# A change to a kernel

A Trainium2 kernel in raw Bass. Each change is traced through the code before it is run; then its result is given, and at the end why.

## The inputs

From the reference program:

~~~python
kernel_name = 'mk_adaln_d4_jaxref_r8_522ac5'
~~~

The reference program's inputs, by name, type and shape:

~~~text
L0_attn_x: float32 [16, 256, 128]
L0_attn_W_in: float32 [128, 512]
L0_attn_b_in: float32 [512]
L0_attn_conv_k: float32 [4, 1, 256]
L0_attn_conv_b: float32 [256]
L0_attn_A_log: float32 [256, 16]
L0_attn_W_xp: float32 [256, 48]
L0_attn_b_xp: float32 [48]
L0_attn_W_dt: float32 [16, 256]
L0_attn_b_dt: float32 [256]
L0_attn_D_ssm: float32 [256]
L0_attn_W_out: float32 [256, 128]
L0_attn_b_out: float32 [128]
L0_ffn_w_gate: float32 [352, 128]
L0_ffn_w_up: float32 [352, 128]
L0_ffn_w_down: float32 [128, 352]
L0_c: float32 [16, 128]
L0_wmod: float32 [128, 768]
L1_attn_Wq: float32 [128, 128]
L1_attn_bq: float32 [128]
L1_attn_Wk: float32 [128, 128]
L1_attn_bk: float32 [128]
L1_attn_Wv: float32 [128, 128]
L1_attn_bv: float32 [128]
L1_attn_Wo: float32 [128, 128]
L1_attn_bo: float32 [128]
L1_attn_lq1: float32 [16, 8]
L1_attn_lk1: float32 [16, 8]
L1_attn_lq2: float32 [16, 8]
L1_attn_lk2: float32 [16, 8]
L1_attn_gn_w: float32 [16, 8]
L1_attn_gn_b: float32 [16, 8]
L1_ffn_Wqkv: float32 [6, 128, 3072]
L1_ffn_q_scale: float32 [6, 64]
L1_ffn_k_scale: float32 [6, 64]
L1_ffn_Wo: float32 [6, 1024, 128]
L1_ffn_ln_g: float32 [6, 128]
L1_ffn_ln_b: float32 [6, 128]
L1_ffn_W1: float32 [6, 128, 682]
L1_ffn_b1: float32 [6, 682]
L1_ffn_W2: float32 [6, 341, 128]
L1_ffn_b2: float32 [6, 128]
L1_c: float32 [16, 128]
L1_wmod: float32 [128, 768]
L2_attn_Wq: float32 [128, 128]
L2_attn_bq: float32 [128]
L2_attn_Wk: float32 [128, 32]
L2_attn_bk: float32 [32]
L2_attn_Wv: float32 [128, 32]
L2_attn_bv: float32 [32]
L2_attn_Wo: float32 [128, 128]
L2_attn_bo: float32 [128]
L2_ffn_router_w: float32 [128, 8]
L2_ffn_router_b: float32 [8]
L2_ffn_routed_w1: float32 [8, 128, 64]
L2_ffn_routed_w3: float32 [8, 128, 64]
L2_ffn_routed_w2: float32 [8, 64, 128]
L2_ffn_shared_w1: float32 [2, 128, 64]
L2_ffn_shared_w3: float32 [2, 128, 64]
L2_ffn_shared_w2: float32 [2, 64, 128]
L2_c: float32 [16, 128]
L2_wmod: float32 [128, 768]
L3_attn_w_q: float32 [1024, 128]
L3_attn_w_k: float32 [1024, 128]
L3_attn_w_v: float32 [1024, 128]
L3_attn_w_o: float32 [128, 1024]
L3_ffn_w1: float32 [512, 128]
L3_ffn_b1: float32 [512]
L3_ffn_w2: float32 [128, 512]
L3_ffn_b2: float32 [128]
L3_c: float32 [16, 128]
L3_wmod: float32 [128, 768]
~~~

## The kernel

This version passes the check below. Parts that the changes do not touch are left out, as marked.

~~~python
import itertools
from contextlib import ExitStack
import numpy as np
import concourse.bass as bass
from concourse import mybir
P = 128
ALU = mybir.AluOpType
ACT = mybir.ActivationFunctionType
AX = mybir.AxisListType
F32 = mybir.dt.float32
BF16 = mybir.dt.bfloat16
I32 = mybir.dt.int32
# ... lines 13 to 33 left out
    core = Core()
    core.nc, core.ctx = nc, ctx
    core.B, core.S, core.D = x_in.shape
    def sb(name, shape, dt=F32):
        return ctx.enter_context(nc.sbuf_tensor(name, shape, dt))
    core.x = sb("x", [P, core.B, core.S])
    core.mod = sb("mod", [P, LAYERS, 6, core.B])
    core.ident = sb("ident", [P, P])
    core.mean_w = sb("mean_w", [P, P])
    core.center_w = sb("center_w", [P, P])
    core.eps = sb("eps", [P, 1])
    return core
def stage_load(core, T):
    nc, B, S = core.nc, core.B, core.S
    TT = B * S // P
    with ExitStack() as ctx:
        sg = Signals(nc, ctx, "ld")
        def sb(name, shape, dt=F32):
            return ctx.enter_context(nc.sbuf_tensor(name, shape, dt))
# ... lines 53 to 72 left out
        def _(act):
# ... lines 74 to 77 left out
            nc.scalar.activation(den[:, :, :], cT[:, :, :], ACT.Exp, scale=-1.0).then_inc(sg["exp"], 1)
# ... lines 79 to 106 left out
        def _(dve):
            dve.wait_ge(sg["exp"], 1)
            nc.vector.tensor_scalar(den[:, :, :], den[:, :, :], 1.0, None, ALU.add).then_inc(sg["dve"], 1)
            dve.wait_ge(sg["dve"], 1)
            nc.vector.reciprocal(den[:, :, :], den[:, :, :]).then_inc(sg["dve"], 1)
# ... lines 112 to 120 left out
            for m in (SCALE_A, SCALE_B):
                nc.vector.tensor_scalar(core.mod[:, :, m, :], mods[:, :, m, :], 1.0, None, ALU.add)
# ... lines 123 to 130 left out
            nc.vector.tensor_scalar(gsign[:, :, :, :], gsign[:, :, :, :], -1.0, None, ALU.add).then_inc(sg["gate"], 1)
# ... lines 132 to 136 left out
    nc, B, S = core.nc, core.B, core.S
# ... lines 138 to 140 left out
        sg = Signals(nc, ctx, "st")
# ... lines 142 to 179 left out
class AdaNorm:
    def __init__(self, core, ctx, sg, layer, shift, scale, buffers=None):
        nc = core.nc
        self.core, self.sg, self.layer, self.shift, self.scale = core, sg, layer, shift, scale
# ... lines 184 to 194 left out
        sg, core = self.sg, self.core
# ... lines 196 to 206 left out
    def act(self, act):
        nc, sg, core = self.core.nc, self.sg, self.core
        act.preload_act_table_set(LOG_EXP)
        for n in range(self.items + 1):
# ... lines 211 to 215 left out
            if n >= 1:
# ... lines 217 to 222 left out
                nc.scalar.activation(self.rstd[:, m % 4, :], self.rstd[:, m % 4, :], ACT.Exp, scale=-0.5).then_inc(sg["ln_rstd"], 1)
    def dve(self, dve, between=lambda n: None):
        nc, sg, core = self.core.nc, self.sg, self.core
        between(0)
        for m in range(self.items):
# ... lines 228 to 232 left out
            for b in (2 * m, 2 * m + 1):
                last = nc.vector.tensor_scalar(self.h[:, b, :], self.h[:, b, :], core.mod[:, self.layer, self.scale, b:b + 1],
                                               core.mod[:, self.layer, self.shift, b:b + 1], ALU.mult, ALU.add)
            last.then_inc(sg["h"], 1)
def add_residual(core, sg, dve, n, tmp, b, layer, gate):
    xb = core.x[:, bass.ds(b, 1), :].rearrange("p b s -> p (b s)")
    return core.nc.vector.scalar_tensor_tensor(out=xb, in0=tmp, scalar=core.mod[:, layer, gate, bass.ds(b, 1)],
                                               in1=xb, op0=ALU.mult, op1=ALU.add)
# ... lines 241 to 245 left out
class SmallHeads:
    H, DH = 16, 8
    def __init__(self, core, ctx, sg, name, causal, v_cols):
        nc, S = core.nc, core.S
        self.core, self.sg, self.causal, self.v_cols = core, sg, causal, v_cols
        def sb(n, shape, dt=F32):
            return ctx.enter_context(nc.sbuf_tensor(f"{name}_{n}", shape, dt))
# ... lines 253 to 268 left out
        self.blocks = [(qt, kt) for qt in range(2) for kt in range(2) if not (causal and kt > qt)]
# ... lines 270 to 275 left out
        sg, nc = self.sg, self.core.nc
# ... lines 277 to 283 left out
    def pe(self, pe, n, j):
        sg, H = self.sg, self.H
# ... lines 286 to 296 left out
        def turn(h):
            pe.wait_ge(sg["exp"], H * n + h + 1)
            wait(pe, sg["probT"], H * n + h - 1)
            for qt, kt in self.blocks:
# ... lines 301 to 303 left out
        def values(h):
# ... lines 305 to 307 left out
            for qt in range(2):
                kts = [kt for a, kt in self.blocks if a == qt]
# ... lines 310 to 321 left out
        nc, sg, H = self.core.nc, self.sg, self.H
# ... lines 323 to 345 left out
        nc, sg, H = self.core.nc, self.sg, self.H
# ... lines 347 to 356 left out
    def dve_out(self, dve, n, j, recip, out):
        nc, sg, H = self.core.nc, self.sg, self.H
        dve.wait_ge(sg["exp"], H * (n + 1))
        nc.vector.reciprocal(recip, self.total[:, j, :, :]).then_inc(sg["recip"], 1)
# ... lines 361 to 367 left out
def shape_constants(T):
    f32 = np.float32
    out = {}
    S, DH, H = T["L0_attn_x"].shape[1], 8, 16
# ... lines 372 to 390 left out
    twice = lambda low, high: low + np.roll(high, DH, axis=-1)
# ... lines 392 to 414 left out
    DIM, WIN = 64, 32
    half = np.arange(0, DIM, 2, dtype=f32)
    inv_freq = (f32(1.0) / f32(10000.0) ** (half / f32(DIM))).astype(f32)
    tok = np.arange(S, dtype=f32)
    ang = (tok[:, None] * inv_freq[None]).astype(f32).astype(np.float64)
    base = ((half + f32(0.4 * DIM)) / f32(1.4 * DIM)).astype(np.float64)
# ... lines 421 to 462 left out
def stage_binary_ffn(core, T):
    nc, B, S = core.nc, core.B, core.S
# ... lines 465 to 467 left out
    with ExitStack() as ctx:
        sg = Signals(nc, ctx, "bf")
        def sb(name, shape, dt=F32):
            return ctx.enter_context(nc.sbuf_tensor("bf_" + name, shape, dt))
# ... lines 472 to 481 left out
        tmp = sb("tmp", [P, 2, W])
        ps_w = psum("ps_w", [P, 2, HT, P])
        ps_h = psum("ps_h", [P, HT, W])
        ps_o = psum("ps_o", [P, 2, W])
        items = B // 2
        block = ctx.enter_context(nc.Block())
        @block.sync
        def _(sp):
            sp.dma_start(raw[:, 0, :, :], T["L3_ffn_w1"].rearrange("(t p) d -> p t d", p=P)).then_inc(sg["w_in"], 16)
            sp.dma_start(raw[:, 1, :, :].rearrange("p t c -> p (t c)"), T["L3_ffn_w2"]).then_inc(sg["w_in"], 16)
            with nc.allow_non_contiguous_dma("biases"):
                sp.dma_start(b1[:, :], T["L3_ffn_b1"].rearrange("(t p) -> p t", p=P)).then_inc(sg["b_in"], 16)
                sp.dma_start(b2[:, :], T["L3_ffn_b2"].rearrange("(p a) -> p a", a=1)).then_inc(sg["b_in"], 16)
        @block.tensor
        def _(pe):
            pe.wait_ge(sg["w_bin"], 1)
            for k in range(2):
                for t in range(HT):
                    last = pe.transpose(ps_w[:, k, t, :], raw[:, k, t, :], core.ident[:, :])
            last.then_inc(sg["w_turned"], 1)
            pe.wait_ge(sg["wT"], 1)
            ln.pe(pe)
            pe.wait_ge(sg["ln_normed"], items)
            pe.wait_ge(sg["h"], items)
            def item(n, j):
                for t in range(HT):
                    if t == 0:
                        wait(pe, sg["gelu"], HT * n)
                    pe.matmul(ps_h[:, t, :], wT[:, 0, t, :], ln.h[:, bass.ds(2 * n, 2), :].rearrange("p b s -> p (b s)"),
                              start=True, stop=True).then_inc(sg["hidden"], 1)
                wait(pe, sg["biased"], n - 1)
                for t in range(HT):
                    pe.wait_ge(sg["gelu"], HT * n + t + 1)
                    last = pe.matmul(ps_o[:, j, :], wT[:, 1, t, :], hid[:, j, t, :], start=(t == 0), stop=(t == HT - 1))
                last.then_inc(sg["out"], 1)
            pairs(pe, items, item)
        @block.scalar
        def _(act):
            act.wait_ge(sg["w_in"], 32)
            for t in range(HT):
                nc.scalar.activation(size[:, 0, t, :], raw[:, 0, t, :], ACT.Abs, accum_out=alpha[:, t:t + 1])
            nc.scalar.activation(size[:, 1, :, :], raw[:, 1, :, :], ACT.Abs, accum_out=alpha[:, HT:HT + 1]).then_inc(sg["alpha"], 1)
            act.wait_ge(sg["alpha"], 1)
            nc.scalar.activation(size[:, :, :, :], raw[:, :, :, :], ACT.Sign).then_inc(sg["sign"], 1)
            ln.act(act)
            act.wait_ge(sg["b_in"], 32)
            def item(n, j):
                wait(act, sg["out"], n - 1)
                for t in range(HT):
                    act.wait_ge(sg["hidden"], HT * n + t + 1)
                    nc.scalar.activation(hid[:, j, t, :], ps_h[:, t, :], ACT.Gelu, bias=b1[:, t:t + 1]).then_inc(sg["gelu"], 1)
                act.wait_ge(sg["out"], n + 1)
                wait(act, sg["added"], n - 1)
                nc.scalar.activation(tmp[:, j, :], ps_o[:, j, :], ACT.Identity, bias=b2[:, 0:1]).then_inc(sg["biased"], 1)
            pairs(act, items, item)
        @block.vector
        def _(dve):
            dve.wait_ge(sg["alpha"], 1)
            nc.vector.tensor_scalar(alpha[:, 0:HT], alpha[:, 0:HT], 1.0 / P, None, ALU.mult)
            nc.vector.tensor_scalar(alpha[:, HT:HT + 1], alpha[:, HT:HT + 1], 1.0 / H, None, ALU.mult).then_inc(sg["bin"], 1)
            dve.wait_ge(sg["bin"], 1)
            dve.wait_ge(sg["sign"], 1)
            for t in range(HT):
                nc.vector.scalar_tensor_tensor(out=size[:, 0, t, :], in0=size[:, 0, t, :], scalar=alpha[:, t:t + 1],
                                               in1=raw[:, 0, t, :], op0=ALU.mult, op1=ALU.subtract)
            nc.vector.scalar_tensor_tensor(out=size[:, 1, :, :].rearrange("p a b -> p (a b)"),
                                           in0=size[:, 1, :, :].rearrange("p a b -> p (a b)"), scalar=alpha[:, HT:HT + 1],
                                           in1=raw[:, 1, :, :].rearrange("p a b -> p (a b)"), op0=ALU.mult,
                                           op1=ALU.subtract).then_inc(sg["bin"], 1)
            dve.wait_ge(sg["bin"], 2)
            nc.vector.tensor_tensor(raw[:, :, :, :].rearrange("p a b c -> p (a b c)"),
                                    raw[:, :, :, :].rearrange("p a b c -> p (a b c)"),
                                    size[:, :, :, :].rearrange("p a b c -> p (a b c)"), ALU.add).then_inc(sg["w_bin"], 1)
            dve.wait_ge(sg["w_turned"], 1)
            nc.vector.tensor_copy(wT[:, :, :, :], ps_w[:, :, :, :]).then_inc(sg["wT"], 1)
            ln.dve(dve)
            def item(n, j):
                dve.wait_ge(sg["biased"], n + 1)
                for k in range(2):
                    last = add_residual(core, sg, dve, n, tmp[:, j, k * S:(k + 1) * S], 2 * n + k, 3, GATE_B)
# ... lines 562 to 568 stand in the diff
        self.scale = sb(name + "_scale", [P, blocks, 1])
        self.half = sb(name + "_half", [P, blocks, 1])
# ... lines 571 to 576 stand in the diff
        act.wait_ge(ready, n + 1)
        wait(act, sg[name + "_done"], n)
        nc.scalar.activation(self.mag[:, :, :], src, ACT.Abs).then_inc(sg[name + "_mag"], 1)
        nc.scalar.activation(self.sign[:, :, :], src, ACT.Sign).then_inc(sg[name + "_sign"], 1)
    def pool(self, pool, n):
        sg, name = self.sg, self.name
        pool.wait_ge(sg[name + "_sign"], n + 1)
        pool.wait_ge(sg[name + "_half"], n + 1)
        pool.tensor_tensor(self.sign[:, :, :], self.sign[:, :, :], self.half[:, :, :].to_broadcast([P, self.blocks, 16]),
                           ALU.mult).then_inc(sg[name + "_signed"], 1)
    def dve(self, dve, n, src, dst, read=0):
        nc, sg, name, shape = self.nc, self.sg, self.name, [P, self.blocks, 16]
        def flat(t):
            return t[:, :, :].rearrange("p a b -> p (a b)")
        step = [0]
        def done(ins):
            step[0] += 1
            ins.then_inc(sg[name + "_step"], 1)
            dve.wait_ge(sg[name + "_step"], self.STEPS * n + step[0])
        done(nc.vector.tensor_reduce(self.amax[:, :, 0], src, AX.X, ALU.max, apply_absolute_value=True))
# ... lines 597 to 621 stand in the diff
        nc.vector.tensor_tensor(dst, self.level[:, :, :], self.sign[:, :, :], ALU.mult).then_inc(sg[name + "_done"], 1)
        yield
def stage_fp4_ffn(core, T):
    nc, B, S = core.nc, core.B, core.S
    I = T["L0_ffn_w_gate"].shape[0]
    IT = (I + P - 1) // P
    IB = I // 16
    DB = P // 16
    rows = [min(P, I - t * P) for t in range(IT)]
    with ExitStack() as ctx:
        sg = Signals(nc, ctx, "fp")
        def sb(name, shape, dt=F32):
            return ctx.enter_context(nc.sbuf_tensor("fp_" + name, shape, dt))
        def psum(name, shape, dt=F32):
            return ctx.enter_context(nc.psum_tensor("fp_" + name, shape, dt))
        ln = AdaNorm(core, ctx, sg, 0, SHIFT_B, SCALE_B)
        WB = 2 * IT * DB + IB
        qw = Quantizer(core, sb, sg, "qw", WB)
        qx = Quantizer(core, sb, sg, "qx", 2 * DB)
        qh = Quantizer(core, sb, sg, "qh", 2 * IB)
        wraw = sb("wraw", [P, WB, 16])
        wgu = sb("wgu", [P, 2, I])
        wd = sb("wd", [P, IT, P])
        h_tok = sb("h_tok", [P, 2 * DB, 16])
        hq = sb("hq", [P, 2, P])
        hqT = sb("hqT", [P, 2, P])
        gate = sb("gate", [P, 2, I])
        hid = sb("hid", [P, 2, I])
        hidq = sb("hidq", [P, 2, I])
        hidT = sb("hidT", [P, IT, S])
        h_fixed = sb("h_fixed", [P, 2, S])
        ps_a = psum("ps_a", [P, 512])
        ps_b = psum("ps_b", [P, 512])
        ps_g = psum("ps_g", [P, 2, 512])
        ps_u = psum("ps_u", [P, 2, 512])
        ps_t = psum("ps_t", [P, 512])
        ps_o = psum("ps_o", [P, 512])
        flat = "p a b -> p (a b)"
        blocked = "p t (a b) -> p (t a) b"
        down = wraw[:, 2 * IT * DB:WB, :].rearrange(flat)
        block = ctx.enter_context(nc.Block())
        @block.sync
        def _(sp):
            sp.wait_ge(sg["w_zero"], 1)
            for k, name in enumerate(("L0_ffn_w_gate", "L0_ffn_w_up")):
                for t in range(IT):
                    c = (k * IT + t) * DB
                    sp.dma_start(wraw[0:rows[t], c:c + DB, :].rearrange(flat), T[name][t * P:t * P + rows[t], :]).then_inc(sg["w_in"], 16)
            sp.dma_start(wraw[:, 2 * IT * DB:WB, :].rearrange(flat), T["L0_ffn_w_down"]).then_inc(sg["w_in"], 16)
        def run(eng, first, item):
            first()
            pairs(eng, B - 2, item)
            item(B - 2, 0, nxt=1)
            item(B - 1, 1, nxt=0)
        def fresh(n):
            return isinstance(n, int) and n == 0
        @block.gpsimd
        def _(pool):
            pool.memset(wraw[:, :, :], 0.0).then_inc(sg["w_zero"], 1)
            pool.wait_ge(sg["w_in"], 16 * (2 * IT + 1))
            pool.sem_inc(sg["w_ready"], 1)
            def fixed(n, j):
                wait(pool, sg["h_turned"], n - 1)
                pool.tensor_copy(h_fixed[:, j, :], ln.h[:, bass.ds(n, 1), :].rearrange("p b s -> p (b s)")).then_inc(sg["h_fixed"], 1)
            def first():
                qw.pool(pool, 0)
                pool.wait_ge(sg["h"], B // 2)
                fixed(0, 0)
                fixed(1, 1)
                qx.pool(pool, 0)
            def item(n, j, nxt=2):
                if nxt == 2:
                    fixed(n + 2, j)
                if nxt:
                    qx.pool(pool, n + 1)
                qh.pool(pool, n)
            run(pool, first, item)
        @block.tensor
        def _(pe):
            def turn_h(n, j):
# ... lines 702 to 706 left out
            def turn_weights():
                pe.wait_ge(sg["qw_done"], 1)
                m = 0
                for k in range(2):
                    for t in range(IT):
                        wait(pe, sg["wT"], m - 1)
                        src = wraw[:, (k * IT + t) * DB:(k * IT + t + 1) * DB, :].rearrange(flat)
# ... lines 714 to 762 left out
        def _(act):
            def tokens(n):
                act.wait_ge(sg["h_turned"], n + 1)
                wait(act, sg["qx_done"], n)
                act.copy(h_tok[:, :, :].rearrange(flat), ps_a[:, 0:S]).then_inc(sg["h_tok"], 1)
# ... lines 768 to 779 left out
            def gates(n):
                act.wait_ge(sg["qx_taken"], n + 1)
                wait(act, sg["up"], n)
                act.copy(hqT[:, :, :].rearrange(flat), ps_b[:, 0:S]).then_inc(sg["hqT"], 1)
# ... lines 784 to 849 left out
def stage_gqa_attention(core, T):
    nc, B, S = core.nc, core.B, core.S
    H, DH, R, K, TOP = 16, 8, 4, 32, 16
    PAIRS, GROUPS = H // 2 * B, H // R * B
    ITEM = H // 2
    SLOTS = ITEM * (B + 4)
    with ExitStack() as ctx:
        sg = Signals(nc, ctx, "gq")
        def sb(name, shape, dt=F32):
            return ctx.enter_context(nc.sbuf_tensor("gq_" + name, shape, dt))
# ... lines 860 to 905 left out
        def _(pool):
# ... lines 907 to 915 left out
            def key(G):
# ... lines 917 to 923 left out
                pool.tensor_tensor(k[:, n % 2, g, :], raw[:, 0, :], raw[:, 1, :], ALU.add).then_inc(sg["k_in"], 1)
            def hide(p):
                pool.wait_ge(sg["exp"], p + 1)
                for side in range(2):
                    blocks = prob[:, p // 2 % 2, 2 * (p % 2) + side, :].rearrange("p (a q) -> p a q", q=P)[:, 0:3:2, :]
                    last = pool.affine_select(out=blocks, in_=blocks, compare_op=ALU.is_ge, fill=0.0,
# ... lines 930 to 938 left out
        def _(pe):
# ... lines 940 to 1028 left out
            for slot in range(SLOTS):
# ... lines 1030 to 1048 left out
                for half in range(2):
                    for side in range(2):
                        if first is not None:
                            scores(first, side, half)
                    for side in range(2):
                        if second is not None:
                            scores_turned(second, side, half)
# ... lines 1056 to 1103 left out
        def _(dve):
# ... lines 1105 to 1107 left out
            def query(u):
# ... lines 1109 to 1112 left out
                for s in range(2):
                    last = nc.vector.scalar_tensor_tensor(out=q[:, n % 2, g + s, :], in0=ps_p[:, s, :], scalar=qbias[:, g + s:g + s + 1],
                                                          in1=rope[:, 0, :], op0=ALU.add, op1=ALU.mult)
                last.then_inc(sg["q_in"], 1)
            def values_in(n):
# ... lines 1118 to 1120 left out
                for t in range(2):
                    last = nc.vector.tensor_tensor(v[:, n % 2, t, :, 0:DH], ps_i[:, t, 0:32].rearrange("p (h d) -> p h d", h=4),
                                                   bv[:, :].rearrange("p (h d) -> p h d", h=4), ALU.add)
                last.then_inc(sg["v_in"], 1)
            def maxima(p):
# ... lines 1126 to 1131 left out
                for side in range(2):
                    c = 32 * (2 * (p % 2) + side) + TOP
                    for qt in range(2):
                        last = nc.vector.tensor_tensor_reduce(
                            out=masked[:, side, qt, P * (1 - qt):S], in0=ps_s[:, side, qt, 0:P * (qt + 1)], in1=mask[:, P * (1 - qt):S],
                            scale=1.0, scalar=-3e38, op0=ALU.add, op1=ALU.max,
                            accum_out=nmax[:, G % 2, qt, c:c + 1]).then_inc(sg["row_max"], 1)
            def shift(G):
                j, g = G // 4 % 2, G % 4
                dve.wait_ge(sg["max_turned"], G + 1)
                nc.vector.tensor_tensor(q[:, j, g, :], q[:, j, g, :], ps_x[:, 0, :], ALU.add).then_inc(sg["q_shifted"], 1)
            def normalise(G):
# ... lines 1144 to 1148 left out
                nc.vector.reciprocal(recip[:, G % 2, :, :], turned[:, :, :, DH]).then_inc(sg["recip"], 1)
# ... lines 1150 to 1172 left out
def stage_diff_attention(core, T):
    nc, B, S = core.nc, core.B, core.S
    H, DH, R, K = 16, 8, 4, 32
    PAIRS, GROUPS = H // 2 * B, H // R * B
    ITEM = H // 2
    SLOTS = ITEM * (B + 4)
    with ExitStack() as ctx:
        sg = Signals(nc, ctx, "df")
        def sb(name, shape, dt=F32):
            return ctx.enter_context(nc.sbuf_tensor("df_" + name, shape, dt))
# ... lines 1183 to 1234 left out
        def _(pe):
# ... lines 1236 to 1323 left out
            for slot in range(SLOTS):
# ... lines 1325 to 1344 left out
                for half in range(2):
                    for side in range(2):
                        if first is not None:
                            scores(first, side, half)
                    for side in range(2):
                        if second is not None:
                            scores_turned(second, side, half)
        @block.scalar
        def _(act):
# ... lines 1354 to 1358 left out
            def query(u):
# ... lines 1360 to 1363 left out
                for s in range(2):
                    last = nc.scalar.activation(q[:, n % 2, g + s, :], ps_p[:, s, :], ACT.Identity,
                                                bias=qbias[:, g + s:g + s + 1], scale=qscale[:, g + s:g + s + 1])
# ... lines 1367 to 1389 left out
            def spread(n):
# ... lines 1391 to 1393 left out
                nc.scalar.activation(stat[:, n % 2, 4:5], stat[:, n % 2, 3:4], ACT.Exp, scale=-0.5).then_inc(sg["g_rstd"], 1)
# ... lines 1395 to 1416 left out
        def _(dve):
# ... lines 1418 to 1421 left out
            for i in range(2):
                nc.vector.tensor_reduce(lsum[:, i, :], lprod[:, i, :, :], AX.X, ALU.add).then_inc(sg["lsum"], 1)
# ... lines 1424 to 1427 left out
            nc.vector.tensor_scalar(qscale[:, :], qscale[:, :], 0.8, 8.0 ** -0.5, ALU.add, ALU.mult).then_inc(sg["qscale"], 1)
# ... lines 1429 to 1431 left out
            def key(u):
# ... lines 1433 to 1436 left out
                for s in range(2):
                    last = nc.vector.tensor_scalar(k[:, n % 2, g + s, :], ps_p[:, s, :], bias[:, 1, g + s:g + s + 1], None, ALU.add)
                last.then_inc(sg["k_in"], 1)
            def values_in(n):
# ... lines 1441 to 1443 left out
                for t in range(2):
                    last = nc.vector.tensor_tensor(v[:, n % 2, t, :, 0:DH], ps_i[:, t, 0:P].rearrange("p (h d) -> p h d", h=H),
                                                   bv[:, :].rearrange("p (h d) -> p h d", h=H), ALU.add)
# ... lines 1447 to 1456 left out
            def shift(G):
                j, g = G // 4 % 2, G % 4
                dve.wait_ge(sg["max_turned"], G + 1)
                nc.vector.tensor_tensor(q[:, j, g, :], q[:, j, g, :], ps_x[:, 0, :], ALU.add).then_inc(sg["q_shifted"], 1)
            def normalise(G):
# ... lines 1462 to 1466 left out
                nc.vector.reciprocal(recip[:, G % 2, :, :], turned[:, :, :, DH]).then_inc(sg["recip"], 1)
# ... lines 1468 to 1479 left out
            def group_norm(n):
# ... lines 1481 to 1485 left out
                nc.vector.tensor_scalar(o_feat[:, j, :], o_feat[:, j, :], stat[:, j, 5:6], col[:, 2:3], ALU.mult, ALU.add).then_inc(sg["o_normed"], 1)
# ... lines 1487 to 1507 left out
def stage_causal_attention(core, T):
    nc, B, S = core.nc, core.B, core.S
    OT = T["L3_attn_w_q"].shape[0] // P
    INV = float(OT * P) ** -0.5
    with ExitStack() as ctx:
        sg = Signals(nc, ctx, "ca")
        def sb(name, shape, dt=F32):
            return ctx.enter_context(nc.sbuf_tensor("ca_" + name, shape, dt))
# ... lines 1516 to 1652 left out
        def _(dve):
# ... lines 1654 to 1658 left out
            def maxima(n, j):
                dve.wait_ge(sg["scores"], n + 1)
                wait(dve, sg["turned"], n - 1)
                nc.vector.scalar_tensor_tensor(out=prob[:, j, :, :].rearrange("p a b -> p (a b)"),
                                               in0=ps_s[:, j, 0:3, :].rearrange("p a b -> p (a b)"), scalar=INV,
                                               in1=mask[:, :, :].rearrange("p a b -> p (a b)"), op0=ALU.mult,
                                               op1=ALU.add).then_inc(sg["masked"], 1)
# ... lines 1666 to 1670 left out
            def normalize(n, j):
                dve.wait_ge(sg["exp"], n + 1)
                nc.vector.reciprocal(total[:, j, :], total[:, j, :]).then_inc(sg["recip"], 1)
# ... lines 1674 to 1689 left out
def stage_local_transformer(core, T):
    nc, B, S = core.nc, core.B, core.S
# ... lines 1692 to 1699 left out
    with ExitStack() as ctx:
        sg = Signals(nc, ctx, "lt")
        def sb(name, shape, dt=F32):
            return ctx.enter_context(nc.sbuf_tensor("lt_" + name, shape, dt))
# ... lines 1704 to 1857 left out
        def _(pool):
# ... lines 1859 to 1877 left out
            def rotated(m, u):
                pool.wait_ge(sg["qk_read"], 4 * m.n + u + 1)
                pool.tensor_tensor(qk[:, u, :, :], qk[:, u, :, :], rot[:, u % 2, :, :], ALU.add).then_inc(sg["added"], 1)
# ... lines 1881 to 1904 left out
        def _(pe):
# ... lines 1906 to 1962 left out
            def attend(m, half):
                for i in range(4 * half, 4 * half + 4):
# ... lines 1965 to 1967 left out
                if half == 1:
# ... lines 1969 to 2077 left out
        def _(act):
# ... lines 2079 to 2087 left out
            def inverse_norm(m, u):
# ... lines 2089 to 2092 left out
                nc.scalar.activation(log[:, u, :], log[:, u, :], ACT.Ln, scale=4.0 ** LIFT, bias=least[:, 1:2]).then_inc(sg["ln_norm"], 1)
                act.wait_ge(sg["ln_norm"], 4 * m.n + u + 1)
                act.wait_ge(sg["qk"], 4 * m.n + u - 3)
                nc.scalar.activation(rnorm[:, u, :, 0], log[:, u, :], ACT.Exp, scale=-0.5).then_inc(sg["rnorm"], 1)
# ... lines 2097 to 2123 left out
            def ffn_rstd(n):
# ... lines 2125 to 2128 left out
                nc.scalar.activation(rstd[:, :], rstd[:, :], ACT.Exp, scale=-0.5).then_inc(sg["f_var"], 1)
# ... lines 2130 to 2179 left out
            def next_layer(l, back, front):
# ... lines 2181 to 2186 left out
                nc.scalar.activation(w_1[:, :], raw_1[:, :], ACT.Identity, scale=raw_v[:, 0:1]).then_inc(sg["w_1"], 1)
            run(act, body, next_layer)
        @block.vector
        def _(dve):
# ... lines 2191 to 2208 left out
            def sum_squares(m, u):
                dve.wait_ge(sg["square"], 4 * m.n + u + 1)
                dve.wait_ge(sg["floor"], 4 * m.n + u - 3)
                nc.vector.tensor_reduce(norm[:, u, :], sq[:, u % 2, :].rearrange("p (h d) -> p h d", h=H), AX.X, ALU.add).then_inc(sg["sumsq"], 1)
# ... lines 2213 to 2219 left out
            def sums(m, t):
                dve.wait_ge(sg["exp"], 2 * m.n + t + 1)
                dve.wait_ge(sg["prob"], 2 * m.n + t - 1)
                nc.vector.tensor_reduce(total[:, t, :, 0], prob[:, t, :, :], AX.X, ALU.add).then_inc(sg["sum"], 1)
                dve.wait_ge(sg["sum"], 2 * m.n + t + 1)
                nc.vector.reciprocal(total[:, t, :, :], total[:, t, :, :]).then_inc(sg["recip"], 1)
            def y_of(n):
                return y[:, bass.ds(n.b, 1), :].rearrange("p b s -> p (b s)")
            def attended(n):
# ... lines 2229 to 2231 left out
                nc.vector.tensor_tensor(xs2[0:64, 0:S], y_of(n)[0:64, :], attn[0:64, :], ALU.add)
                nc.vector.tensor_tensor(xs2[64:P, 1:S + 1], y_of(n)[64:P, :], attn[64:P, :], ALU.add).then_inc(sg["xs2"], 1)
# ... lines 2234 to 2237 left out
            def hidden(n):
# ... lines 2239 to 2241 left out
                for t in range(FT):
                    r = frows[t]
                    last = nc.vector.scalar_tensor_tensor(out=hid[0:r, t, :], in0=X1[0:r, S * t:S * t + S], scalar=b_up[0:r, 0, t:t + 1],
                                                          in1=gel[0:r, t, :], op0=ALU.add, op1=ALU.mult)
                last.then_inc(sg["ffn_h"], 1)
            def ffn_out(n):
                dve.wait_ge(sg["f_down"], n.n + 1)
                for k in range(2):
                    r = 64 * k
                    last = nc.vector.scalar_tensor_tensor(out=y_of(n)[r:r + 64, :], in0=ffn[r:r + 64, :], scalar=b_out[r:r + 64, 0:1],
                                                          in1=xs2[r:r + 64, k:S + k], op0=ALU.add, op1=ALU.add)
# ... lines 2253 to 2279 left out
            def next_layer(l, back, front):
# ... lines 2281 to 2294 left out
                nc.vector.tensor_tensor(b_up[:, :, 0:FT - 1], given[:, :, 0:FT - 1], sums[:, :, 0:FT - 1], ALU.add)
                r = frows[FT - 1]
                nc.vector.tensor_tensor(b_up[0:r, :, FT - 1:], given[0:r, :, FT - 1:], sums[0:r, :, FT - 1:], ALU.add).then_inc(sg["b_up"], 1)
# ... lines 2298 to 2301 left out
def stage_mamba(core, T):
    nc, B, S = core.nc, core.B, core.S
# ... lines 2304 to 2312 left out
    with ExitStack() as ctx:
        sg = Signals(nc, ctx, "mb")
        def sb(name, shape, dt=F32):
            return ctx.enter_context(nc.sbuf_tensor("mb_" + name, shape, dt))
# ... lines 2317 to 2328 left out
        A = sb("A", [P, CT, N])
# ... lines 2330 to 2357 left out
        flat = "p a b -> p (a b)"
# ... lines 2359 to 2387 left out
        def _(sp):
# ... lines 2389 to 2411 left out
            def phase(n, j, g):
                if g == 4:
# ... lines 2414 to 2422 left out
                    for name, low, high in (("b_soon", 0, SOON), ("b_late", SOON, N)):
                        sp.dma_start(bs[:, j, 0, low:high, :].rearrange("p n s -> p (n s)"),
                                     rows[j:j + 1, S * low:S * high].to_broadcast([P, S * (high - low)])).then_inc(sg[name], 16)
            run(sp, idle, idle, phase, idle, idle)
        @block.gpsimd
        def _(pool):
# ... lines 2429 to 2447 left out
            def phase(n, j, g):
# ... lines 2449 to 2466 left out
                if g == 6:
                    pool.wait_ge(sg["relu"], n + 1)
                    pool.wait_ge(sg["soft_log"], n + 1)
                    pool.tensor_tensor(dt[:, j, :, :], dt[:, j, :, :], soft[:, :, :], ALU.add).then_inc(sg["dt"], 1)
# ... lines 2471 to 2559 left out
        def _(act):
# ... lines 2561 to 2566 left out
            def ahead(n, j, g):
# ... lines 2568 to 2570 left out
                for t in range(CT):
                    for k in range(2):
                        last = nc.scalar.activation(decay[:, g % 2, t, k, 1:], dt[:, j, t, 1:], ACT.Exp,
                                                    scale=A[:, t, 2 * g + k:2 * g + k + 1])
# ... lines 2575 to 2581 left out
            def phase(n, j, g):
# ... lines 2583 to 2598 left out
                if g == 4:
# ... lines 2600 to 2605 left out
                    nc.scalar.activation(soft[:, :, :], soft[:, :, :], ACT.Exp, scale=-1.0).then_inc(sg["soft_exp"], 1)
# ... lines 2607 to 2623 left out
        def _(dve):
# ... lines 2625 to 2630 left out
            def here(n, j, g):
# ... lines 2632 to 2634 left out
                nc.vector.tensor_tensor_scan(state[:, g % 2, :, :, :].rearrange("p a b s -> p (a b s)"),
                                             decay[:, g % 2, :, :, :].rearrange("p a b s -> p (a b s)"),
                                             drive[:, g % 2, :, :, :].rearrange("p a b s -> p (a b s)"), 0.0,
                                             ALU.mult, ALU.add).then_inc(sg["scanned"], 1)
# ... lines 2639 to 2643 left out
            def back(n, j, g):
                if g == 0:
# ... lines 2646 to 2648 left out
                    nc.vector.tensor_tensor(y[:, j, :, :].rearrange(flat), ps_y[:, :], cz[:, j, 2:4, :].rearrange(flat),
# ... lines 2650 to 2656 left out
def stage_moe(core, T):
    nc, B, S = core.nc, core.B, core.S
    E = T["L2_ffn_router_w"].shape[1]
    PAIRS = E // 2 + 1
# ... lines 2661 to 2663 left out
    with ExitStack() as ctx:
        sg = Signals(nc, ctx, "mo")
        def sb(name, shape, dt=F32):
            return ctx.enter_context(nc.sbuf_tensor("mo_" + name, shape, dt))
# ... lines 2668 to 2694 left out
        STEPS = PAIRS * items
# ... lines 2696 to 2719 left out
        def _(pe):
# ... lines 2721 to 2766 left out
            for q in range(STEPS):
                for i in turns(q):
                    turn(i)
                if q + 2 < STEPS:
# ... lines 2771 to 2773 left out
        def _(act):
# ... lines 2775 to 2794 left out
            for q in range(STEPS):
                for i in turns(q):
                    turned(i)
                if q + 2 < STEPS:
                    silu(q + 2)
        @block.vector
        def _(dve):
            ln.dve(dve)
            dve.wait_ge(sg["w_in"], 16 * LOADS)
            def maxima(g):
                dve.wait_ge(sg["logits"], g + 1)
                ps = ps_r[:, g % 2, 0:TT * E].rearrange("p (t e) -> p t e", e=E)
                nc.vector.tensor_tensor(logit[:, g, :, :], ps, br[:, :, :].to_broadcast([P, TT, E]), ALU.add).then_inc(sg["logit_read"], 1)
# ... lines 2808 to 2812 left out
            def choose(g):
                steps = 14
                made = 0
                def done(ins):
                    nonlocal made
                    made += 1
                    ins.then_inc(sg["route"], 1)
                    return steps * g + made
                def after(value):
                    dve.wait_ge(sg["route"], value)
                for k, src in enumerate((logit, rest)):
                    if k == 1:
                        after(done(nc.vector.tensor_reduce(top[:, g, 1, :, 0], src[:, g, :, :], AX.X, ALU.max)))
                        yield
                    after(done(nc.vector.tensor_tensor(cand[:, g, :, :], src[:, g, :, :], top[:, g, k, :, :].to_broadcast([P, TT, E]), ALU.is_equal)))
                    yield
                    after(done(nc.vector.tensor_tensor(cand[:, g, :, :], cand[:, g, :, :], rank[:, :, :].to_broadcast([P, TT, E]), ALU.mult)))
                    yield
                    after(done(nc.vector.tensor_reduce(ctop[:, g, :, 0], cand[:, g, :, :], AX.X, ALU.max)))
                    yield
                    after(done(nc.vector.tensor_tensor(best[:, g, k, :, :], cand[:, g, :, :], ctop[:, g, :, :].to_broadcast([P, TT, E]), ALU.is_equal)))
                    yield
                    if k == 0:
                        after(done(nc.vector.scalar_tensor_tensor(out=rest[:, g, :, :].rearrange("p t e -> p (t e)"),
                                                                  in0=best[:, g, 0, :, :].rearrange("p t e -> p (t e)"), scalar=-1e30,
                                                                  in1=logit[:, g, :, :].rearrange("p t e -> p (t e)"), op0=ALU.mult, op1=ALU.add)))
                        yield
                after(done(nc.vector.tensor_tensor(best[:, g, 0, :, :], best[:, g, 0, :, :], best[:, g, 1, :, :], ALU.add)))
                yield
                dve.wait_ge(sg["route_exp"], g + 1)
                after(done(nc.vector.tensor_tensor(gate[:, g, :, :], gate[:, g, :, :], best[:, g, 0, :, :], ALU.mult)))
                yield
                after(done(nc.vector.tensor_reduce(gsum[:, g, :, 0], gate[:, g, :, :], AX.X, ALU.add)))
                yield
                after(done(nc.vector.reciprocal(gsum[:, g, :, :], gsum[:, g, :, :])))
                yield
# ... lines 2849 to 2870 left out
            for q in range(STEPS):
# ... lines 2872 to 2881 left out
        core = open_core(nc, ctx, T["L0_attn_x"])
# ... lines 2883 to 2900 left out
~~~

## The check

Each version is built for the chip and then run in the instruction-level simulator with its race detector on. The run must end, and the outputs must be finite and agree with the reference within bounds. A version can fail by a data race, a semaphore race, a deadlock, NaN or inf, wrong values, a read of memory that it has not written, or a refusal by the build. The simulator fills memory that was never written with NaN and refuses most reads of bytes that still belong to an earlier tile. The race detector takes semaphore waits and drains, with what follows from them, as order. Queue order serves between TensorE's matmuls and transposes, except in the row-tile case below; on another engine it does not order a compute instruction's write after an earlier compute instruction's read, whatever the distance. It also counts as data races, when nothing orders them, two engines on one PSUM bank and 32-partition quadrant, reads included; two matmuls from different row tiles of one tiling mode into one bank and quadrant; and two Pool instructions in which different Q7 cores both read or both write the same 16 partitions, the cores being counted from each operand's start partition. A wait on an engine's compute instruction covers its earlier compute instructions. Most reads of SBUF or PSUM bytes last written under another tensor's name are refused, padding included.

## Change 1, to the kernel above

~~~diff
--- before.py
+++ after.py
@@ -562,7 +562,7 @@
                 last.then_inc(sg["added"], 1)
             pairs(dve, items, item)
 class Quantizer:
-    STEPS = 11
+    STEPS = 8
     def __init__(self, core, sb, sg, name, blocks):
         self.nc, self.sg, self.name = core.nc, sg, name
         self.amax = sb(name + "_amax", [P, blocks, 1])
@@ -571,6 +571,7 @@
         self.mag = sb(name + "_mag", [P, blocks, 16])
         self.sign = sb(name + "_sign", [P, blocks, 16])
         self.level = sb(name + "_level", [P, blocks, 16])
+        self.low = sb(name + "_low", [P, blocks, 16])
         self.blocks = blocks
     def act(self, act, n, src, ready):
         nc, sg, name = self.nc, self.sg, self.name
@@ -597,25 +598,26 @@
         yield
         done(nc.vector.tensor_scalar(self.scale[:, :, :], self.amax[:, :, :], 1.0 / 6.0, 1e-12, ALU.mult, ALU.max))
         nc.vector.tensor_scalar(self.half[:, :, :], self.scale[:, :, :], 0.5, None, ALU.mult).then_inc(sg[name + "_half"], 1)
-        done(nc.vector.reciprocal(self.amax[:, :, :], self.scale[:, :, :]))
+        dve.wait_ge(sg[name + "_half"], n + 1)
+        done(nc.vector.reciprocal(self.amax[:, :, :], self.half[:, :, :]))
         dve.wait_ge(sg[name + "_mag"], n + 1)
         done(nc.vector.tensor_tensor(self.mag[:, :, :], self.mag[:, :, :], self.amax[:, :, :].to_broadcast(shape), ALU.mult))
         yield
-        dve.wait_ge(sg[name + "_half"], n + 1)
-        done(nc.vector.tensor_scalar(flat(self.level), flat(self.mag), 5.0, 2.0, ALU.is_gt, ALU.mult))
+        bits = flat(self.level).bitcast(I32)
+        done(nc.vector.tensor_scalar(bits, flat(self.mag).bitcast(I32), 0x7F800000, None, ALU.bitwise_and))
         yield
-        for mid in (3.5, 2.5):
-            done(nc.vector.scalar_tensor_tensor(out=flat(self.level), in0=flat(self.mag), scalar=mid, in1=flat(self.level),
-                                                op0=ALU.is_gt, op1=ALU.add))
-            yield
-        done(nc.vector.tensor_scalar(flat(self.level), flat(self.level), 2.0, None, ALU.mult))
+        done(nc.vector.scalar_tensor_tensor(out=flat(self.level), in0=flat(self.level), scalar=0.25 - 2.0 ** -23, in1=flat(self.mag),
+                                            op0=ALU.mult, op1=ALU.add))
         yield
-        for mid in (1.75, 1.25, 0.75):
-            done(nc.vector.scalar_tensor_tensor(out=flat(self.level), in0=flat(self.mag), scalar=mid, in1=flat(self.level),
-                                                op0=ALU.is_gt, op1=ALU.add))
-            yield
-        nc.vector.scalar_tensor_tensor(out=flat(self.level), in0=flat(self.mag), scalar=0.25, in1=flat(self.level),
-                                       op0=ALU.is_gt, op1=ALU.add).then_inc(sg[name + "_level"], 1)
+        done(nc.vector.tensor_scalar(bits, bits, 0x7FC00000, None, ALU.bitwise_and))
+        yield
+        done(nc.vector.tensor_scalar(flat(self.low), flat(self.mag), 1.5, -2.0, ALU.is_gt, ALU.add))
+        yield
+        done(nc.vector.scalar_tensor_tensor(out=flat(self.low), in0=flat(self.mag), scalar=0.5, in1=flat(self.low),
+                                            op0=ALU.is_gt, op1=ALU.add))
+        yield
+        nc.vector.scalar_tensor_tensor(out=flat(self.level), in0=flat(self.level), scalar=2.0, in1=flat(self.low),
+                                       op0=ALU.max, op1=ALU.add).then_inc(sg[name + "_level"], 1)
         dve.wait_ge(sg[name + "_level"], n + 1)
         dve.wait_ge(sg[name + "_signed"], n + 1)
         wait(dve, sg[name + "_taken"], read)
~~~

### Trace

1. The diff, hunk by hunk.
 - Hunk 1: `STEPS` goes from 11 to 8. It is the stride of the wait on `name + "_step"`.
 - Hunk 2: new SBUF tensor `low`, [P, blocks, 16] fp32, one for each of `qw`, `qx`, `qh`.
 - Hunk 3, head: the wait on `_half` moves up before the reciprocal, which now reads `half` instead of `scale`.
 - Hunk 3, body: the comparison ladder over `level` becomes an int32 mask, an add of part of the binade, a second mask, two comparisons into `low`, and a final max/add that signals `_level`. No PSUM is touched.

2. The stride. `done` does `step[0] += 1`, then `ins.then_inc(sg[name + "_step"], 1)`, then `dve.wait_ge(sg[name + "_step"], self.STEPS * n + step[0])`. Is the number of `done` calls in one run of the generator equal to `STEPS`? In the old code the calls are: reduce 1, scale 2, reciprocal 3, mag product 4, `5.0` comparison 5, mids 3.5 and 2.5 for 6 and 7, doubling 8, mids 1.75, 1.25 and 0.75 for 9, 10 and 11. The 0.25 comparison signals `_level`. That is 11, and the constant was 11, so the printed code accounts for every call.

3. The new code: reduce 1, scale 2, reciprocal 3, mag product 4, first mask 5, binade add 6, second mask 7, `low` from `1.5` 8, `low` from `0.5` 9. The final `scalar_tensor_tensor` has its own `_level` increment, and the `half` op uses `_half`. That is 9 increments per item against `STEPS = 8`. The old lines 597 to 621 lie wholly in the hunk, and the reduce is printed just before it, so no hidden call changes the count.

4. Values for n = 0: waits for 1 to 9, with the semaphore at 0 when the item begins. Each wait needs exactly the increment of the instruction in front of it. Item 0 is properly ordered, and `qw` runs only n = 0 (`qw.pool(pool, 0)`, and `qw_done` is awaited at 1), so the weights are safe.

5. Values for n = 1 in `qx`: the semaphore already stands at 9. The reduce writes `amax` and will make it 10, but its wait is `8 * 1 + 1 = 9`, met before the reduce finishes. The next instruction is `tensor_scalar(self.scale..., self.amax..., 1.0 / 6.0, ...)`, which reads `amax`. Does another wait sit between them? The `yield` returns to the caller, whose interleaving is partly left out, but the next lines of this generator hold none of their own before the scale op. A caller's wait on some later increment of DVE work interleaved there could cover the reduce, so this first pair alone is not the firmest evidence.

6. A firmer pair, with no yield: `done(... self.scale ..., self.amax ...)` is step 2 of item 1, increment 11. Its wait asks for 10, which the reduce supplies. The `half` op follows immediately and reads `scale`: `tensor_scalar(self.half[:, :, :], self.scale[:, :, :], 0.5, ...)`. Between the write of `scale` and this read, the only wait is for 10, which the reduce's increment satisfies. The Trainium skill, on the VectorE drain, states that it does not make a same-engine read-after-write safe without a semaphore. The race detector likewise takes waits, not DVE queue order, as order here. This read of `scale` is unordered.

7. Does the moved wait `dve.wait_ge(sg[name + "_half"], n + 1)` repair it? It comes after the `half` op has been issued, so it cannot order that op behind the scale write. It does cover the scale op for what follows, and it makes the reciprocal's read of `half` sound. The reciprocal itself is increment 12, but its wait asks for 11. The mag product then reads `amax`, and the intervening `_mag` wait is on the scalar engine's `ACT.Abs`, which does not depend on this reciprocal. A second unordered pair stands there, again with no yield.

8. A middle and a late item. For item n the base is 9n and the wait for step s is 8n + s, so the shortfall is n increments: at n = 4, step 2 asks for 34 while 36 were posted by earlier items. The waits grow weaker with every item. Item n = 1 is reached: `first` runs `qx.pool(pool, 0)`, then each `item` with nonzero `nxt` runs `qx.pool(pool, n + 1)`, and the last call is `item(B - 1, 1, nxt=0)`. `qh` also sees n up to B - 1. A register-held n in the paired loop gives the same numbers.

9. Is the arithmetic otherwise sound? `amax` now holds 1/half, so `mag` is doubled, between 0 and about 12. Adding 0.25 - 2^-23 of the binade and keeping one mantissa bit rounds to 1, 1.5 times a power of two. At the tie 2.5: 2.5 + 0.5 - 2^-22 is below 3 and masks to 2, as the old strict comparison gave. At 10: just under 12, giving 8. At 11: 13 - 2^-20, giving 12. For `low`: mag at most 0.5 gives -2, so max(level, 2) + low = 0; up to 1.5 gives 1; above gives 2 or more. The old ladder gives the same set {0, 1, 2, 3, 4, 6, 8, 12}. Values are not the fault.

10. Operand legality. Both masks read and write int32 views in SBUF of fp32 bytes with one bitwise op. The skill's raw-bit section says AND is exact on the 32-bit lane and an immediate is a raw pattern. How the builder encodes the integer is not printed, though nothing shown points to a refusal. `low` is written at step 8 before step 9 reads it, under its own name, and at n = 0 it is ordered. Zeroed weights give mag 0 with scale floored at 1e-12, hence no NaN.

11. Space: `low` costs 64 bytes times blocks per partition for each quantizer. `I` is 352 by the list of inputs, but the buffers of `AdaNorm` are in left-out lines, so the total cannot be formed.

12. Is this a semaphore race instead? Every `_step` increment comes from the vector engine in queue order, and the counter never clears in the printed code. The wait is merely met early, leaving data accesses uncovered; the step 6 pair conflicts on `scale` directly. No wait exceeds what is posted, since 8n + s never passes 9n + s, so nothing hangs.

13. Weighing: the count 9 against `STEPS = 8` leaves the n = 1 read of `scale` by the `half` op, and the read of `amax` by the mag product, without order on every schedule. Wrong values could only follow from that same missing order. The forecast is a data race on the quantizer's SBUF scratch, first at item 1.

Verdict before the run: it fails with a data race (chance of passing: 3 in 100).

### Result

The version failed with a data race.

~~~text
RaceCondition: Single-core race (core 0)
READ(fp_qx_amax) without proper synchronization with prior op WRITE(fp_qx_amax) which is DVE instruction #386, but this READ is only synchronized with DVE instructions through #384.
Prior Instruction I-3039 : DVE TensorReduce wait:S[fp_h_tok]>=2 out=[dt.float32@fp_qx_amax_set:[[16, 128], [1, 16]]] in=[dt.float32@fp_h_tok_set:[[256, 128], [16, 16], [1, 16]]] op=AluOpType.max axis=AxisListType.X apply_absolute_value=True  update:S[fp_qx_step]++1
Current Instruction I-3041 : DVE TensorScalarPtr wait:S[fp_qx_step]>=9 out=[dt.float32@fp_qx_scale_set:[[16, 128], [1, 16]]] in=[dt.float32@fp_qx_amax_set:[[16, 128], [1, 16]], 0.16666666666666666, 0.000000000001] op0=AluOpType.mult reverse0=False op1=AluOpType.max reverse1=False apply_transpose=False is_tensor_scalar_addr=False is_scalar_tensor_tensor=False is_tensor_tensor_scan=False negate_second_output=False  update:S[fp_qx_step]++1
~~~

## Trying a fix

Step 3 found the miscount and step 5 the reported pair: the reduce, DVE instruction #386, writes `fp_qx_amax`, and the scale op's `S[fp_qx_step]>=9` is met by item 0, covering only through #384. The repair tried here makes `STEPS` equal the nine `done` calls.

~~~diff
--- before.py
+++ after.py
@@ -563,5 +563,5 @@
             pairs(dve, items, item)
 class Quantizer:
-    STEPS = 8
+    STEPS = 9
     def __init__(self, core, sb, sg, name, blocks):
         self.nc, self.sg, self.name = core.nc, sg, name
~~~

With stride 9, step s of item n waits for 9n + s, exactly the count its own instruction brings, for `qx` and `qh` alike; no wait exceeds what is posted. Reuse of `low` and `level` in the next item follows the `_level` wait and the new step waits. Space is unchanged from a version that built. What remains is a value fault or a race in later items that the early stop hid; the rounding at the midpoints traces clean. Chance of passing: 91 in 100.

The patched version passed the check.

The run confirms that the stride alone was at fault: with nine posts and `STEPS = 9` the check passes (not run on a chip). The patch cures the fault and gives up nothing of the change. The try's "covering only through #384" credits too much to the step wait: item 0's ninth post is the second `low` comparison, and the later `_level` wait also orders the final max/add after it. The try's account of reuse holds for `low` and for `level`: the last read of `level` is the `dst` multiply after that `_level` wait, and the next item's step waits cover it. The next item's first mask is also ordered after this read through `_done`, the scalar engine's `wait(act, sg[name + "_done"], n)` and the `_mag` wait.

## Why change 1 failed

The rule comes from the check: order between vector instructions is taken from semaphore waits and drains, not from the queue. A wait inside `done` orders its own instruction only if the posts before that instruction's own cannot have met it, so `STEPS` must equal the `done` calls per item. Before the change, 11 calls against a stride of 11 protected these lines.

A chip is likely harmed (not run). The Trainium skill's VectorE page says the DRAIN does not make a same-engine read-after-write safe, and reports stale tail reads measured between adjacent ops. The adjacent `scale` write and `half` read, with a wait for 10 that the reduce meets, has that form.

The trace in hindsight. The forecast was right, and by the real cause. Steps 3 and 5 decided it, and both hold.

Step 5 left open whether a caller's wait, in left-out lines, covered the reduce. The message settles that: it did not, and this `amax` pair is the one reported. Step 13 named only the later pairs, the `scale` read by the `half` op and the `amax` read by the mag product; the message does not reach them. The patched version leaves neither open, since its waits at item 1 ask for 11 and 12.

The pass also bears out step 9 on the arithmetic and settles the doubts of steps 10 and 11 on the int32 masks and space, for the simulator and build only.

To carry over. When a rewrite changes how many instructions post to a counted semaphore, recount the posts per item against the stride constant and evaluate the waits at item 1, because item 0 is correct with any stride.
